# A change to a kernel

A Trainium2 kernel in Tile for eight cores. Each change is traced through the code before it is run; then its result is given, and at the end why.

## The inputs

From the reference program:

~~~python
kernel_name = 'mk_xattn_seq_d1_seqx_r4_661fa9'
~~~

The reference program's inputs, by name, type and shape, before any split over the cores:

~~~text
x: bfloat16 [32, 256, 256]
ctx_768: bfloat16 [32, 256, 192]
L0_xattn_Wq1: bfloat16 [256, 1024]
L0_xattn_Wk1: bfloat16 [256, 1024]
L0_xattn_Wv1: bfloat16 [256, 1024]
L0_xattn_Wo1: bfloat16 [1024, 256]
L0_xattn_bo1: bfloat16 [256]
L0_xattn_Wq2: bfloat16 [256, 1024]
L0_xattn_Wk2: bfloat16 [192, 1024]
L0_xattn_Wv2: bfloat16 [192, 1024]
L0_xattn_Wo2: bfloat16 [1024, 256]
L0_xattn_bo2: bfloat16 [256]
L0_xattn_Wp: bfloat16 [256, 2048]
L0_xattn_bp: bfloat16 [2048]
L0_xattn_W2: bfloat16 [1024, 256]
L0_xattn_b2: bfloat16 [256]
L0_xattn_g1: bfloat16 [256]
L0_xattn_be1: bfloat16 [256]
L0_xattn_g2: bfloat16 [256]
L0_xattn_be2: bfloat16 [256]
L0_xattn_g3: bfloat16 [256]
L0_xattn_be3: bfloat16 [256]
~~~

## The kernel

This version passes the check below.

~~~python
import concourse.bass as bass
from concourse import mybir
from concourse.masks import make_identity
ACT = mybir.ActivationFunctionType
ALU = mybir.AluOpType
F32 = mybir.dt.float32
BF = mybir.dt.bfloat16
NB = 4
H = 16
EPS = 1e-5
P = "L0_xattn_"
GROUPS = ((0, 1, 2), (3, 4, 5), (6, 7))
def input_shard_spec():
    c = ("core_a", "core_b", "hbm")
    return {"x": (c, None, None), "ctx_768": (c, None, None)}
def kernel(tc, ins, outs):
    nc = tc.nc
    out = outs[0]
    pe, act, dve, pool, sp = nc.tensor, nc.scalar, nc.vector, nc.gpsimd, nc.sync
    with (
        tc.block(name="main", schedule_with_timeline_sim=True),
        tc.sbuf_pool(name="const", bufs=1) as cp,
        tc.sbuf_pool(name="work", bufs=2) as wp,
        tc.sbuf_pool(name="att", bufs=2) as ap_,
    ):
        x_sb = cp.tile([128, NB, 2, 256], BF, name="x_sb")
        c_sb = cp.tile([128, NB, 2, 192], BF, name="c_sb")
        def xload(b):
            sp.dma_start(out=x_sb[:, b], in_=ins["x"][b].rearrange("(t p) d -> p t d", p=128))
        def cload(b):
            sp.dma_start(out=c_sb[:, b], in_=ins["ctx_768"][b].rearrange("(t p) d -> p t d", p=128))
        def wload(name, eng, kp=128, split=1):
            w = ins[P + name]
            K, N = w.shape
            t = cp.tile([kp, K // kp, N], BF, name="w_" + name)
            n = N // split
            for s in range(split):
                eng.dma_start(out=t[:, :, s * n:(s + 1) * n],
                              in_=w[:, s * n:(s + 1) * n].rearrange("(k p) n -> p k n", p=kp))
            return t
        def colload(name, n, eng):
            t0 = cp.tile([128, n], BF, name="cb_" + name)
            with nc.allow_non_contiguous_dma(reason="tiny column vectors"):
                eng.dma_start(out=t0[:], in_=ins[P + name][:].rearrange("(k p) -> p k", p=128))
            t = cp.tile([128, n], F32, name="cf_" + name)
            pool.tensor_copy(t[:], t0[:])
            return t
        def rowload(name, eng):
            t = cp.tile([128, 256], BF, name="rb_" + name)
            eng.dma_start(out=t[:], in_=ins[P + name][:].partition_broadcast(128))
            return t
        xload(0)
        g1, be1 = colload("g1", 2, act), colload("be1", 2, act)
        ident = cp.tile([128, 128], BF, name="ident")
        make_identity(nc, ident[:])
        mhalf = cp.tile([128, 2], F32, name="mhalf")
        dve.memset(mhalf[:], -0.5)
        Wq1 = wload("Wq1", act)
        Wk1 = wload("Wk1", sp)
        Wv1 = wload("Wv1", act)
        xload(1)
        cload(0)
        Wk2 = wload("Wk2", sp, 96)
        Wv2 = wload("Wv2", sp, 96)
        Wo1 = wload("Wo1", sp)
        bo1 = rowload("bo1", sp)
        g2, be2 = colload("g2", 2, sp), colload("be2", 2, sp)
        Wq2 = wload("Wq2", sp)
        xload(2)
        cload(1)
        bo2 = rowload("bo2", sp)
        Wo2 = wload("Wo2", sp)
        g3, be3 = colload("g3", 2, sp), colload("be3", 2, sp)
        xload(3)
        cload(2)
        cload(3)
        Wp = wload("Wp", sp)
        W2 = wload("W2", sp)
        bp = colload("bp", 16, sp)
        b2 = rowload("b2", sp)
        evn = [0]
        def evac(o, i):
            evn[0] += 1
            if evn[0] % 2:
                act.copy(o, i)
            else:
                dve.tensor_copy(o, i)
        x1s, x2b = {}, cp.tile([128, NB, 2, 256], F32, name="x2b")
        h3T = cp.tile([128, 2, NB * 256], BF, name="h3T")
        att_in = {}
        with tc.psum_pool(name="ps", bufs=1) as ps:
            def fill(dt=F32):
                return ps.tile([128, 512 if dt == F32 else 1024], dt, name="f", tag="f", bufs=2)
            def layernorm_T(src, g, be, hT, col0):
                mv = wp.tile([128, 2, 2], F32, name="mv", bufs=4)
                for t in range(2):
                    st = wp.tile([128, 6], F32, name="st", bufs=4)
                    dve.bn_stats(st[:], src[:, t])
                    dve.bn_aggr(mv[:, t], st[:])
                ve = wp.tile([128, 2], F32, name="ve", bufs=4)
                rs = wp.tile([128, 2], F32, name="rs", bufs=4)
                pool.tensor_scalar_add(ve[:], mv[:, :, 1], EPS)
                pool.tensor_tensor(rs[:], ve[:], mhalf[:], ALU.pow)
                pt = fill(BF)
                for t in range(2):
                    h = wp.tile([128, 256], BF, name="h", bufs=4)
                    dve.tensor_scalar(h[:], src[:, t], mv[:, t, 0:1], rs[:, t:t + 1], ALU.subtract, ALU.mult)
                    for k in range(2):
                        c0 = k * 256 + t * 128
                        pe.transpose(pt[:, c0:c0 + 128], h[:, k * 128:(k + 1) * 128], ident[:])
                for k in range(2):
                    dve.tensor_scalar(hT[:, k, col0:col0 + 256], pt[:, k * 256:(k + 1) * 256],
                                      g[:, k:k + 1], be[:, k:k + 1], ALU.mult, ALU.add)
            def projT(W, rhs, nk, dst):
                def one(j):
                    pt = fill()
                    for m in range(2):
                        mm = 2 * j + m
                        for k in range(nk):
                            pe.matmul(pt[:, m * 256:(m + 1) * 256], W[:, k, mm * 128:(mm + 1) * 128], rhs[:, k],
                                      start=(k == 0), stop=(k == nk - 1))
                    evac(dst[:, 2 * j:2 * j + 2].rearrange("p a b -> p (a b)"), pt[:])
                return [lambda j=j: one(j) for j in range(4)]
            def projV(W, lhs, nk, dst):
                def one(t, half):
                    pt = fill()
                    for k in range(nk):
                        pe.matmul(pt[:], lhs[:, k, t * 128:(t + 1) * 128], W[:, k, half * 512:(half + 1) * 512],
                                  start=(k == 0), stop=(k == nk - 1))
                    evac(dst[:, t, half * 8:half * 8 + 8, 0:64], pt[:].rearrange("p (h d) -> p h d", d=64))
                return [lambda t=t, half=half: one(t, half) for half in range(2) for t in range(2)]
            def newV(name):
                V = ap_.tile([128, 2, H, 65], BF, name=name)
                pool.memset(V[:, :, :, 64:65], 1.0)
                return V
            def stA(b):
                hT = wp.tile([128, 2, 256], BF, name="hT")
                qT = ap_.tile([128, 8, 256], BF, name="qT")
                kT = ap_.tile([128, 8, 256], BF, name="kT")
                V = newV("V")
                att_in[b, 1] = (qT, kT, V)
                qs, ks, vs = projT(Wq1, hT, 2, qT), projT(Wk1, hT, 2, kT), projV(Wv1, hT, 2, V)
                return [lambda: layernorm_T(x_sb[:, b], g1, be1, hT, 0), qs[0], ks[0], vs[0], vs[1], qs[1], ks[1],
                        qs[2], ks[2], vs[2], vs[3], qs[3], ks[3]]
            def stKV2(b):
                cT = wp.tile([96, 2, 256], BF, name="cT")
                qT = ap_.tile([128, 8, 256], BF, name="qT2")
                kT = ap_.tile([128, 8, 256], BF, name="kT2")
                V = newV("V2")
                att_in[b, 2] = (qT, kT, V)
                def ct():
                    pt = fill(BF)
                    for t in range(2):
                        for k in range(2):
                            c0 = k * 256 + t * 128
                            pe.transpose(pt[0:96, c0:c0 + 128], c_sb[:, b, t, k * 96:(k + 1) * 96], ident[:])
                    dve.tensor_copy(cT[:].rearrange("p a b -> p (a b)"), pt[0:96, 0:512])
                return [ct] + projT(Wk2, cT, 2, kT) + projV(Wv2, cT, 2, V)
            def oproj(oT, Wo, resid, dst):
                pt = fill()
                for qt in range(2):
                    for c in range(8):
                        pe.matmul(pt[:, qt * 256:(qt + 1) * 256], oT[:, c, qt * 128:(qt + 1) * 128], Wo[:, c],
                                  start=(c == 0), stop=(c == 7))
                dve.tensor_tensor(dst.rearrange("p a b -> p (a b)"), pt[:], resid.rearrange("p a b -> p (a b)"), ALU.add)
            def stC(b, oTs):
                def c0():
                    xb = wp.tile([128, 2, 256], F32, name="xb")
                    pool.tensor_tensor(xb[:], x_sb[:, b], bo1[:].unsqueeze(1).broadcast_to([128, 2, 256]), ALU.add)
                    x1 = wp.tile([128, 2, 256], F32, name="x1", bufs=3)
                    x1s[b] = x1
                    oproj(oTs[b, 1], Wo1, xb[:], x1[:])
                h2T = wp.tile([128, 2, 256], BF, name="h2T")
                qT = att_in[b, 2][0]
                return [c0, lambda: layernorm_T(x1s[b][:], g2, be2, h2T, 0)] + projT(Wq2, h2T, 2, qT)
            def stE(b, oTs):
                def e0():
                    x1b = wp.tile([128, 2, 256], F32, name="x1b")
                    pool.tensor_tensor(x1b[:], x1s[b][:], bo2[:].unsqueeze(1).broadcast_to([128, 2, 256]), ALU.add)
                    x2 = wp.tile([128, 2, 256], F32, name="x2")
                    oproj(oTs[b, 2], Wo2, x1b[:], x2[:])
                    layernorm_T(x2[:], g3, be3, h3T, b * 256)
                    pool.tensor_tensor(x2b[:, b], x2[:], b2[:].unsqueeze(1).broadcast_to([128, 2, 256]), ALU.add)
                return [e0]
            def stAtt(b, layer, oTs):
                oT = ap_.tile([128, 8, 256], BF, name="oT")
                oTs[b, layer] = oT
                st = {}
                def unit(grp, gi, p):
                    qT, kT, V = att_in[b, layer]
                    if gi == 0:
                        st["pv"] = [ps.tile([128, 512], F32, name="pv", tag="pv", bufs=2) for _ in range(2)]
                    pv = st["pv"]
                    S = ps.tile([128, 1024], F32, name="s", tag="s", bufs=2)
                    S4 = S[:].rearrange("p (h k q) -> p h k q", h=2, k=2)
                    for kt in range(2):
                        for h in range(2):
                            pe.matmul(S4[:, h, kt], kT[64 * h:64 * h + 64, p, kt * 128:(kt + 1) * 128],
                                      qT[64 * h:64 * h + 64, p], start=True, stop=True)
                    E = ap_.tile([128, 2, 2, 256], BF, name="E", bufs=4)
                    act.activation(E[:].rearrange("p h k q -> p (h k q)"), S[:], ACT.Exp, scale=0.125)
                    for qt in range(2):
                        for h in range(2):
                            c0 = (2 * gi + h) * 65
                            for kt in range(2):
                                pe.matmul(pv[qt][:, c0:c0 + 65], E[:, h, kt, qt * 128:(qt + 1) * 128],
                                          V[:, kt, 2 * p + h], start=(kt == 0), stop=(kt == 1))
                    if gi == len(grp) - 1:
                        n = 2 * len(grp)
                        o = ap_.tile([128, 2, 384], BF, name="o", bufs=3)
                        for qt in range(2):
                            v3 = pv[qt][:, 0:n * 65].rearrange("p (h d) -> p h d", d=65)
                            rc = wp.tile([128, 8], F32, name="rc", bufs=4)
                            dve.reciprocal(rc[:, 0:n], v3[:, :, 64])
                            dve.tensor_tensor(o[:, qt, 0:n * 64].rearrange("p (h d) -> p h d", d=64), v3[:, :, 0:64],
                                              rc[:, 0:n].unsqueeze(2).broadcast_to([128, n, 64]), ALU.mult)
                        pt = fill(BF)
                        for g in range(len(grp)):
                            for qt in range(2):
                                c0 = g * 256 + qt * 128
                                pe.transpose(pt[:, c0:c0 + 128], o[:, qt, g * 128:(g + 1) * 128], ident[:])
                        dve.tensor_copy(oT[:, grp[0]:grp[0] + len(grp)].rearrange("p a b -> p (a b)"), pt[:, 0:n * 128])
                return [lambda grp=grp, gi=gi, p=p: unit(grp, gi, p) for grp in GROUPS for gi, p in enumerate(grp)]
            def weave(units, fills):
                n, done = len(units), 0
                for i, u in enumerate(units):
                    u()
                    want = (len(fills) * (i + 1)) // n
                    for f in fills[done:want]:
                        f()
                    done = want
            oTs = {}
            for f in stA(0):
                f()
            weave(stAtt(0, 1, oTs), stA(1))
            weave(stAtt(1, 1, oTs), stKV2(0) + stC(0, oTs))
            weave(stAtt(0, 2, oTs), stA(2) + stKV2(1)[:1] * 0 + [])
            kv1 = stKV2(1)
            weave(stAtt(2, 1, oTs), stC(1, oTs) + kv1 + stE(0, oTs))
            weave(stAtt(1, 2, oTs), stA(3))
            kv2 = stKV2(2)
            weave(stAtt(3, 1, oTs), stC(2, oTs) + kv2 + stE(1, oTs))
            kv3 = stKV2(3)
            weave(stAtt(2, 2, oTs), stC(3, oTs) + kv3)
            weave(stAtt(3, 2, oTs), stE(2, oTs))
            for f in stE(3, oTs):
                f()
        mine = cp.tile([128, NB, 2, 256], BF, name="mine")
        every = cp.tile([128, 8, NB, 512], BF, name="every")
        with (
            tc.psum_pool(name="ps2", bufs=1, reuse_waits="tile") as ps,
            tc.collective(replica_groups=[list(range(8))], shared_outs=[every[:]], sems=4) as cc,
        ):
            for g in range(2):
                rhs = [h3T[:, k, g * 512:(g + 1) * 512] for k in range(2)]
                fT = ap_.tile([128, 8, 512], BF, name="fT", bufs=1)
                for m in range(8):
                    pg = ps.tile([128, 512], F32, name="pg", bufs=3)
                    pa = ps.tile([128, 512], F32, name="pa", bufs=3)
                    for half, pt in ((1, pg), (0, pa)):
                        mm = m + 8 * half
                        for k in range(2):
                            pe.matmul(pt[:], Wp[:, k, mm * 128:(mm + 1) * 128], rhs[k], start=(k == 0), stop=(k == 1))
                    ge = wp.tile([128, 512], BF, name="ge", bufs=3)
                    act.activation(ge[:], pg[:], ACT.Gelu, bias=bp[:, 8 + m:9 + m])
                    dve.scalar_tensor_tensor(fT[:, m], pa[:], bp[:, m:m + 1], ge[:], ALU.add, ALU.mult)
                for bb in range(2):
                    b = 2 * g + bb
                    pt = ps.tile([128, 512], F32, name="py", bufs=2)
                    for t in range(2):
                        for c in range(8):
                            pe.matmul(pt[:, t * 256:(t + 1) * 256],
                                      fT[:, c, bb * 256 + t * 128:bb * 256 + t * 128 + 128], W2[:, c],
                                      start=(c == 0), stop=(c == 7))
                    dve.tensor_tensor(mine[:, b].rearrange("p a b -> p (a b)"), pt[:],
                                      x2b[:, b].rearrange("p a b -> p (a b)"), ALU.add)
                    cc.remote_dma_broadcast_einops(every[:, :, b], mine[:, b].rearrange("p t d -> p (t d)"),
                                                   remote_sem=cc.sems[b], repeat="R p f -> S p R f")
                    cc.wait_inc(cc.sems[b], 16, acquire=[every[:, :, b]])
                    o4 = out.rearrange("(r b) (t p) d -> b t p r d", b=NB, p=128)
                    e4 = every[:, :, b].rearrange("p r (t d) -> t p r d", t=2)
                    for t in range(2):
                        (sp, act)[t].dma_start(out=o4[b, t], in_=e4[t])
~~~

## The check

Each version is built for the chip and then run in the instruction-level simulator with its race detector on. The run must end, and the outputs must be finite and agree with the reference within bounds. A version can fail by a data race, a semaphore race, a deadlock, NaN or inf, wrong values, a read of memory that it has not written, or a refusal by the build. The simulator fills memory that was never written with NaN and refuses most reads of bytes that still belong to an earlier tile. Tile gives a tile its slot at its first write; tiles of one tag take their slots in the order in which the code first writes them, while other ready work may be reordered; a deadlock over slots is found when the kernel is built.

## Change 1, to the kernel above

~~~diff
--- before.py
+++ after.py
@@ -78,20 +78,20 @@
         W2 = wload("W2", sp)
         bp = colload("bp", 16, sp)
         b2 = rowload("b2", sp)
-        evn = [0]
-        def evac(o, i):
-            evn[0] += 1
-            if evn[0] % 2:
+        x1s = {}
+        xb = cp.tile([128, NB, 2, 256], F32, name="xb")
+        x2b = xb
+        h3T = cp.tile([128, 2, NB * 256], BF, name="h3T")
+        att_in, oTs = {}, {}
+        def evac(o, i, who):
+            if who == "a":
                 act.copy(o, i)
             else:
                 dve.tensor_copy(o, i)
-        x1s, x2b = {}, cp.tile([128, NB, 2, 256], F32, name="x2b")
-        h3T = cp.tile([128, 2, NB * 256], BF, name="h3T")
-        att_in = {}
-        with tc.psum_pool(name="ps", bufs=1) as ps:
+        with tc.psum_pool(name="ps", bufs=1) as ps, tc.manual_schedule(engines={mybir.EngineType.PE}):
             def fill(dt=F32):
                 return ps.tile([128, 512 if dt == F32 else 1024], dt, name="f", tag="f", bufs=2)
-            def layernorm_T(src, g, be, hT, col0):
+            def ln_stats(src):
                 mv = wp.tile([128, 2, 2], F32, name="mv", bufs=4)
                 for t in range(2):
                     st = wp.tile([128, 6], F32, name="st", bufs=4)
@@ -101,151 +101,204 @@
                 rs = wp.tile([128, 2], F32, name="rs", bufs=4)
                 pool.tensor_scalar_add(ve[:], mv[:, :, 1], EPS)
                 pool.tensor_tensor(rs[:], ve[:], mhalf[:], ALU.pow)
+                h = wp.tile([128, 2, 256], BF, name="h", bufs=4)
+                for t in range(2):
+                    dve.tensor_scalar(h[:, t], src[:, t], mv[:, t, 0:1], rs[:, t:t + 1], ALU.subtract, ALU.mult)
+                return h
+            def ln_T(h, g, be, hT, col0):
                 pt = fill(BF)
-                for t in range(2):
-                    h = wp.tile([128, 256], BF, name="h", bufs=4)
-                    dve.tensor_scalar(h[:], src[:, t], mv[:, t, 0:1], rs[:, t:t + 1], ALU.subtract, ALU.mult)
-                    for k in range(2):
+                for k in range(2):
+                    for t in range(2):
                         c0 = k * 256 + t * 128
-                        pe.transpose(pt[:, c0:c0 + 128], h[:, k * 128:(k + 1) * 128], ident[:])
+                        pe.transpose(pt[:, c0:c0 + 128], h[:, t, k * 128:(k + 1) * 128], ident[:])
                 for k in range(2):
                     dve.tensor_scalar(hT[:, k, col0:col0 + 256], pt[:, k * 256:(k + 1) * 256],
                                       g[:, k:k + 1], be[:, k:k + 1], ALU.mult, ALU.add)
-            def projT(W, rhs, nk, dst):
-                def one(j):
+            def projT(W, rhs, dst):
+                def one(j, who):
                     pt = fill()
                     for m in range(2):
                         mm = 2 * j + m
-                        for k in range(nk):
+                        for k in range(2):
                             pe.matmul(pt[:, m * 256:(m + 1) * 256], W[:, k, mm * 128:(mm + 1) * 128], rhs[:, k],
-                                      start=(k == 0), stop=(k == nk - 1))
-                    evac(dst[:, 2 * j:2 * j + 2].rearrange("p a b -> p (a b)"), pt[:])
-                return [lambda j=j: one(j) for j in range(4)]
-            def projV(W, lhs, nk, dst):
-                def one(t, half):
+                                      start=(k == 0), stop=(k == 1))
+                    evac(dst[:, 2 * j:2 * j + 2].rearrange("p a b -> p (a b)"), pt[:], who)
+                return [(0.525, lambda who, j=j: one(j, who)) for j in range(4)]
+            def projV(W, lhs, dst):
+                def one(t, half, who):
                     pt = fill()
-                    for k in range(nk):
+                    for k in range(2):
                         pe.matmul(pt[:], lhs[:, k, t * 128:(t + 1) * 128], W[:, k, half * 512:(half + 1) * 512],
-                                  start=(k == 0), stop=(k == nk - 1))
-                    evac(dst[:, t, half * 8:half * 8 + 8, 0:64], pt[:].rearrange("p (h d) -> p h d", d=64))
-                return [lambda t=t, half=half: one(t, half) for half in range(2) for t in range(2)]
+                                  start=(k == 0), stop=(k == 1))
+                    evac(dst[:, t, half * 8:half * 8 + 8, 0:64], pt[:].rearrange("p (h d) -> p h d", d=64), who)
+                return [(0.525, lambda who, t=t, half=half: one(t, half, who)) for half in range(2) for t in range(2)]
             def newV(name):
                 V = ap_.tile([128, 2, H, 65], BF, name=name)
                 pool.memset(V[:, :, :, 64:65], 1.0)
                 return V
             def stA(b):
+                h = ln_stats(x_sb[:, b])
+                pool.tensor_tensor(xb[:, b, 0], x_sb[:, b, 0], bo1[:], ALU.add)
+                pool.tensor_tensor(xb[:, b, 1], x_sb[:, b, 1], bo1[:], ALU.add)
                 hT = wp.tile([128, 2, 256], BF, name="hT")
                 qT = ap_.tile([128, 8, 256], BF, name="qT")
                 kT = ap_.tile([128, 8, 256], BF, name="kT")
                 V = newV("V")
                 att_in[b, 1] = (qT, kT, V)
-                qs, ks, vs = projT(Wq1, hT, 2, qT), projT(Wk1, hT, 2, kT), projV(Wv1, hT, 2, V)
-                return [lambda: layernorm_T(x_sb[:, b], g1, be1, hT, 0), qs[0], ks[0], vs[0], vs[1], qs[1], ks[1],
-                        qs[2], ks[2], vs[2], vs[3], qs[3], ks[3]]
+                qs, ks, vs = projT(Wq1, hT, qT), projT(Wk1, hT, kT), projV(Wv1, hT, V)
+                return [(0.26, lambda who: ln_T(h, g1, be1, hT, 0))] + qs + ks + vs
             def stKV2(b):
                 cT = wp.tile([96, 2, 256], BF, name="cT")
                 qT = ap_.tile([128, 8, 256], BF, name="qT2")
                 kT = ap_.tile([128, 8, 256], BF, name="kT2")
                 V = newV("V2")
                 att_in[b, 2] = (qT, kT, V)
-                def ct():
+                def ct(who):
                     pt = fill(BF)
                     for t in range(2):
                         for k in range(2):
                             c0 = k * 256 + t * 128
                             pe.transpose(pt[0:96, c0:c0 + 128], c_sb[:, b, t, k * 96:(k + 1) * 96], ident[:])
-                    dve.tensor_copy(cT[:].rearrange("p a b -> p (a b)"), pt[0:96, 0:512])
-                return [ct] + projT(Wk2, cT, 2, kT) + projV(Wv2, cT, 2, V)
-            def oproj(oT, Wo, resid, dst):
+                    evac(cT[:].rearrange("p a b -> p (a b)"), pt[0:96, 0:512], "v")
+                return [(0.26, ct)] + projT(Wk2, cT, kT) + projV(Wv2, cT, V)
+            def oproj(oT, Wo, qt, resid, dst):
                 pt = fill()
-                for qt in range(2):
-                    for c in range(8):
-                        pe.matmul(pt[:, qt * 256:(qt + 1) * 256], oT[:, c, qt * 128:(qt + 1) * 128], Wo[:, c],
-                                  start=(c == 0), stop=(c == 7))
-                dve.tensor_tensor(dst.rearrange("p a b -> p (a b)"), pt[:], resid.rearrange("p a b -> p (a b)"), ALU.add)
-            def stC(b, oTs):
-                def c0():
-                    xb = wp.tile([128, 2, 256], F32, name="xb")
-                    pool.tensor_tensor(xb[:], x_sb[:, b], bo1[:].unsqueeze(1).broadcast_to([128, 2, 256]), ALU.add)
-                    x1 = wp.tile([128, 2, 256], F32, name="x1", bufs=3)
-                    x1s[b] = x1
-                    oproj(oTs[b, 1], Wo1, xb[:], x1[:])
+                for c in range(8):
+                    pe.matmul(pt[:, 0:256], oT[:, c, qt * 128:(qt + 1) * 128], Wo[:, c], start=(c == 0), stop=(c == 7))
+                dve.tensor_tensor(dst[:, qt], pt[:, 0:256], resid[:, qt], ALU.add)
+            def stO1(b):
+                x1 = wp.tile([128, 2, 256], F32, name="x1", bufs=3)
+                hs = {}
+                def o(qt):
+                    oproj(oTs[b, 1], Wo1, qt, xb[:, b], x1)
+                    if qt == 1:
+                        hs["h"] = ln_stats(x1)
+                        x1b = wp.tile([128, 2, 256], F32, name="x1b", bufs=3)
+                        for t in range(2):
+                            pool.tensor_tensor(x1b[:, t], x1[:, t], bo2[:], ALU.add)
+                        x1s[b] = x1b
+                return [(1.05, lambda who: o(0)), (1.05, lambda who: o(1))], hs
+            def stQ2(b, hs):
                 h2T = wp.tile([128, 2, 256], BF, name="h2T")
-                qT = att_in[b, 2][0]
-                return [c0, lambda: layernorm_T(x1s[b][:], g2, be2, h2T, 0)] + projT(Wq2, h2T, 2, qT)
-            def stE(b, oTs):
-                def e0():
-                    x1b = wp.tile([128, 2, 256], F32, name="x1b")
-                    pool.tensor_tensor(x1b[:], x1s[b][:], bo2[:].unsqueeze(1).broadcast_to([128, 2, 256]), ALU.add)
-                    x2 = wp.tile([128, 2, 256], F32, name="x2")
-                    oproj(oTs[b, 2], Wo2, x1b[:], x2[:])
-                    layernorm_T(x2[:], g3, be3, h3T, b * 256)
-                    pool.tensor_tensor(x2b[:, b], x2[:], b2[:].unsqueeze(1).broadcast_to([128, 2, 256]), ALU.add)
-                return [e0]
-            def stAtt(b, layer, oTs):
-                oT = ap_.tile([128, 8, 256], BF, name="oT")
-                oTs[b, layer] = oT
-                st = {}
-                def unit(grp, gi, p):
-                    qT, kT, V = att_in[b, layer]
-                    if gi == 0:
-                        st["pv"] = [ps.tile([128, 512], F32, name="pv", tag="pv", bufs=2) for _ in range(2)]
-                    pv = st["pv"]
-                    S = ps.tile([128, 1024], F32, name="s", tag="s", bufs=2)
-                    S4 = S[:].rearrange("p (h k q) -> p h k q", h=2, k=2)
+                return [(0.26, lambda who: ln_T(hs["h"], g2, be2, h2T, 0))] + projT(Wq2, h2T, att_in[b, 2][0])
+            def stO2(b):
+                x2 = wp.tile([128, 2, 256], F32, name="x2")
+                hs = {}
+                def o(qt):
+                    oproj(oTs[b, 2], Wo2, qt, x1s[b], x2)
+                    if qt == 1:
+                        hs["h"] = ln_stats(x2)
+                        for t in range(2):
+                            pool.tensor_tensor(x2b[:, b, t], x2[:, t], b2[:], ALU.add)
+                return ([(1.05, lambda who: o(0)), (1.05, lambda who: o(1))],
+                        [(0.26, lambda who: ln_T(hs["h"], g3, be3, h3T, b * 256))])
+            def du_S(b, layer, j):
+                qT, kT, V = att_in[b, layer]
+                Es = []
+                Ss = [ps.tile([128, 2, 2, 256], F32, name="s", tag="s", bufs=2) for _ in range(2)]
+                for i, S in enumerate(Ss):
+                    p = 2 * j + i
                     for kt in range(2):
                         for h in range(2):
-                            pe.matmul(S4[:, h, kt], kT[64 * h:64 * h + 64, p, kt * 128:(kt + 1) * 128],
+                            pe.matmul(S[:, h, kt], kT[64 * h:64 * h + 64, p, kt * 128:(kt + 1) * 128],
                                       qT[64 * h:64 * h + 64, p], start=True, stop=True)
+                for S in Ss:
                     E = ap_.tile([128, 2, 2, 256], BF, name="E", bufs=4)
-                    act.activation(E[:].rearrange("p h k q -> p (h k q)"), S[:], ACT.Exp, scale=0.125)
-                    for qt in range(2):
-                        for h in range(2):
-                            c0 = (2 * gi + h) * 65
-                            for kt in range(2):
-                                pe.matmul(pv[qt][:, c0:c0 + 65], E[:, h, kt, qt * 128:(qt + 1) * 128],
-                                          V[:, kt, 2 * p + h], start=(kt == 0), stop=(kt == 1))
-                    if gi == len(grp) - 1:
-                        n = 2 * len(grp)
-                        o = ap_.tile([128, 2, 384], BF, name="o", bufs=3)
-                        for qt in range(2):
-                            v3 = pv[qt][:, 0:n * 65].rearrange("p (h d) -> p h d", d=65)
-                            rc = wp.tile([128, 8], F32, name="rc", bufs=4)
-                            dve.reciprocal(rc[:, 0:n], v3[:, :, 64])
-                            dve.tensor_tensor(o[:, qt, 0:n * 64].rearrange("p (h d) -> p h d", d=64), v3[:, :, 0:64],
-                                              rc[:, 0:n].unsqueeze(2).broadcast_to([128, n, 64]), ALU.mult)
-                        pt = fill(BF)
-                        for g in range(len(grp)):
-                            for qt in range(2):
-                                c0 = g * 256 + qt * 128
-                                pe.transpose(pt[:, c0:c0 + 128], o[:, qt, g * 128:(g + 1) * 128], ident[:])
-                        dve.tensor_copy(oT[:, grp[0]:grp[0] + len(grp)].rearrange("p a b -> p (a b)"), pt[:, 0:n * 128])
-                return [lambda grp=grp, gi=gi, p=p: unit(grp, gi, p) for grp in GROUPS for gi, p in enumerate(grp)]
-            def weave(units, fills):
-                n, done = len(units), 0
-                for i, u in enumerate(units):
-                    u()
-                    want = (len(fills) * (i + 1)) // n
-                    for f in fills[done:want]:
-                        f()
-                    done = want
-            oTs = {}
-            for f in stA(0):
-                f()
-            weave(stAtt(0, 1, oTs), stA(1))
-            weave(stAtt(1, 1, oTs), stKV2(0) + stC(0, oTs))
-            weave(stAtt(0, 2, oTs), stA(2) + stKV2(1)[:1] * 0 + [])
+                    act.activation(E[:].rearrange("p h k q -> p (h k q)"), S[:].rearrange("p h k q -> p (h k q)"),
+                                   ACT.Exp, scale=0.125)
+                    Es.append(E)
+                return Es
+            def du_PV(b, layer, p, E):
+                V = att_in[b, layer][2]
+                pv = ps.tile([128, 512], F32, name="pv", tag="pv", bufs=2)
+                for qt in range(2):
+                    for h in range(2):
+                        c0 = (2 * qt + h) * 65
+                        for kt in range(2):
+                            pe.matmul(pv[:, c0:c0 + 65], E[:, h, kt, qt * 128:(qt + 1) * 128], V[:, kt, 2 * p + h],
+                                      start=(kt == 0), stop=(kt == 1))
+                v3 = pv[:, 0:260].rearrange("p (a d) -> p a d", d=65)
+                rc = wp.tile([128, 4], F32, name="rc", bufs=4)
+                dve.reciprocal(rc[:], v3[:, :, 64])
+                o = ap_.tile([128, 2, 128], BF, name="o", bufs=4)
+                dve.tensor_tensor(o[:].rearrange("p q (h d) -> p (q h) d", d=64), v3[:, :, 0:64],
+                                  rc[:].unsqueeze(2).broadcast_to([128, 4, 64]), ALU.mult)
+                return pv, o
+            def du_T(b, layer, p, pv, o):
+                tt = pv[:, 384:512].bitcast(BF)
+                for qt in range(2):
+                    pe.transpose(tt[:, qt * 128:(qt + 1) * 128], o[:, qt], ident[:])
+                dve.tensor_copy(oTs[b, layer][:, p], tt)
+            fillq = []
+            turn = [0]
+            def take(budget, who):
+                i = 0
+                while fillq and budget > 0.2:
+                    c, f = fillq.pop(0)
+                    f(who[min(i, len(who) - 1)])
+                    budget -= c
+                    i += 1
+            pend = {}
+            def finish_T():
+                if "T" in pend:
+                    for args in pend.pop("T"):
+                        du_T(*args)
+            def du(b, layer, j, rest):
+                per = sum(c for c, _ in fillq) / rest
+                finish_T()
+                Es = du_S(b, layer, j) if b is not None else None
+                prev = pend.pop("E", None)
+                take(per * 0.25, "v")
+                Ts = []
+                if prev:
+                    pb, pl, pj, pE = prev
+                    Ts.append((pb, pl, 2 * pj, *du_PV(pb, pl, 2 * pj, pE[0])))
+                    take(per * 0.25, "v")
+                    Ts.append((pb, pl, 2 * pj + 1, *du_PV(pb, pl, 2 * pj + 1, pE[1])))
+                else:
+                    take(per * 0.25, "v")
+                left = sum(c for c, _ in fillq) - per * (rest - 1)
+                take(left, "a")
+                if Ts:
+                    pend["T"] = Ts
+                if Es:
+                    pend["E"] = (b, layer, j, Es)
+            def slot(b, layer, fills, n=4):
+                fillq.extend(fills)
+                if b is not None:
+                    oTs[b, layer] = ap_.tile([128, 8, 256], BF, name="oT", bufs=3)
+                for j in range(n):
+                    du(b, layer, j, n - j)
+            for i, (c, f) in enumerate(stA(0)):
+                f("av"[i % 2])
+            kv0 = stKV2(0)
+            slot(0, 1, stA(1) + kv0[:5])
+            o10, hs0 = stO1(0)
+            a2 = stA(2)
+            slot(1, 1, kv0[5:6] + o10 + kv0[6:] + a2[:5] + stQ2(0, hs0))
+            o11, hs1 = stO1(1)
+            slot(0, 2, a2[5:6] + o11 + a2[6:] + [])
+            q21 = stQ2(1, hs1) if False else None
             kv1 = stKV2(1)
-            weave(stAtt(2, 1, oTs), stC(1, oTs) + kv1 + stE(0, oTs))
-            weave(stAtt(1, 2, oTs), stA(3))
+            a3 = stA(3)
+            o20, l20 = stO2(0)
+            slot(2, 1, kv1[:1] + o20 + kv1[1:5] + stQ2(1, hs1) + kv1[5:] + l20)
+            o12, hs2 = stO1(2)
             kv2 = stKV2(2)
-            weave(stAtt(3, 1, oTs), stC(2, oTs) + kv2 + stE(1, oTs))
+            slot(1, 2, a3[:2] + o12 + a3[2:] + stQ2(2, hs2))
+            o21, l21 = stO2(1)
+            slot(3, 1, kv2[:2] + o21 + kv2[2:] + l21)
+            o13, hs3 = stO1(3)
             kv3 = stKV2(3)
-            weave(stAtt(2, 2, oTs), stC(3, oTs) + kv3)
-            weave(stAtt(3, 2, oTs), stE(2, oTs))
-            for f in stE(3, oTs):
-                f()
-        mine = cp.tile([128, NB, 2, 256], BF, name="mine")
+            slot(2, 2, kv3[:2] + o13 + kv3[2:] + stQ2(3, hs3))
+            o22, l22 = stO2(2)
+            slot(3, 2, [(0.0, lambda who: None)] + o22 + l22)
+            slot(None, 0, [], 2)
+            finish_T()
+            o23, l23 = stO2(3)
+            for c, f in o23 + l23:
+                f("v")
+        mine = x_sb
         every = cp.tile([128, 8, NB, 512], BF, name="every")
         with (
             tc.psum_pool(name="ps2", bufs=1, reuse_waits="tile") as ps,
~~~

### Trace

1. Hunks in order.
   - `evac` loses its counter and takes `who`. `xb` becomes a const F32 tile [128,4,2,256], and `x2b = xb`.
   - The PSUM pool is opened together with `tc.manual_schedule(engines={mybir.EngineType.PE})`, so PE keeps the written order.
   - `layernorm_T` is split into `ln_stats` (tag `h`, now [128,2,256], bufs 4) and `ln_T` (tag `f`).
   - `projT`, `projV`, `stA` and `stKV2` become (cost, function) pairs. `oproj` handles one `qt`. `stC`/`stE` become `stO1`, `stQ2` and `stO2`.
   - The attention unit becomes `du_S` (tag `s`), `du_PV` (tag `pv`) and `du_T` (a bf16 view of `pv` columns 384:512).
   - `take`, `du` and `slot` replace `weave`. `oT` gets bufs=3.
   - `mine = x_sb`.

2. PSUM space. `f` has 2 slots of one bank (512 fp32, or 1024 bf16 = 2048 bytes). `s` has 2 slots of 4096 bytes, so 4 banks. `pv` has 2 banks. The total is 8 of 8. In `du_S` one matmul writes 256 fp32 columns at offset (2h+kt)*256, which never crosses a bank. Space holds.

3. Does the transpose into `pv` damage live sums? `pv` uses columns 0:260, and `tt` is fp32 columns 384:512, viewed as 256 bf16. The Trainium skill's PSUM page says that a 2-byte transpose clears the bank's written bits and leaves other bytes alone. By then every PV group in that bank has ended, and `o`, which the transpose reads, is computed from those columns. Even runs of 128 on 4-byte boundaries land at their own addresses. Closed by `tt = pv[:, 384:512].bitcast(BF)`.

4. `E` and `pv` slots under fixed PE order. `du` j writes two `E` tiles while the previous two await PV, which makes four against bufs=4. Two `pv` tiles are written per `du`, and `finish_T()` stands at the start of the next `du`, ahead of the next pair. S tiles free through ACT's Exp, which waits on no later PE work. No cycle appears here.

5. `xb` as `x2b`. `stA(b)` writes `xb[:, b]`, `oproj` for layer 1 reads it, and `stO2(b)` writes `x2b[:, b, t]` afterwards. One tile, tracked accesses, separate b indices: the overwrite waits for the read. `mine = x_sb` has the same shape and dtype; its last readers, `ln_stats` and the `xb` additions, are ordered before the final writes through the same tracking. Both close.

6. Who writes all of `oT` before `oproj` reads it? The read is `oT[:, c, qt * 128:(qt + 1) * 128]` for c = 0..7. The only writer is `dve.tensor_copy(oTs[b, layer][:, p], tt)` in `du_T`, one p per call. Running the pipeline for slot (0,1):
   - j=0: S of pairs 0,1; no previous `E`.
   - j=1: S of 2,3; PV of 0,1; `pend["T"]` = 0,1.
   - j=2: transposes of 0,1; S of 4,5; PV of 2,3.
   - j=3: transposes of 2,3; S of 6,7; PV of 4,5; `pend["T"]` = 4,5.
   - Next slot, j=0: transposes of 4,5; S of (1,1); PV of 6 and 7; then `pend["T"] = Ts` for 6,7.
   - Next slot, j=1: `finish_T()` writes `oT[:, 6]` and `oT[:, 7]`.

   So a fill that reads `oTs[0, 1]` must be popped in slot (1,1) at j=1 or later.

7. Is `o10` held until then? The fills are `kv0[5:6] + o10 + kv0[6:] + a2[:5] + stQ2(0, hs0)`. `kv0` has 9 entries: ct, four projT, four projV. Costs:
   - `kv0[5:6]`: 0.525
   - `o10`: 2.10
   - `kv0[6:]`: 1.575
   - `a2[:5]`: 0.26 + 2.10 = 2.36
   - `stQ2`: 2.36

   The sum is 8.92. Could leftovers from slot (0,1) lengthen the queue? At its last `du`, rest=1 and `left` equals the whole remaining sum. `take` stops only at a budget of 0.2 or less, below every cost there, so the queue ends empty.

   At j=0, `per` = 8.92/4 = 2.23 and each quarter is 0.5575. The first `take` pops `kv0[5]`, leaving 0.0325, and stops. After PV of pair 6, the second `take(per * 0.25, "v")` starts at 0.5575 > 0.2 and pops the first entry of `o10`. Then `left` = 7.345 - 6.69 = 0.655, which pops the second. Both run at j=0, before pairs 6 and 7 are transposed.

8. Could a dependency still hold these matmuls back? Tile orders a read after writes already traced. The copies for p=6,7 are traced in the next `du`, so they become writes that follow the read. PE's kept order also puts the c=6 and c=7 matmuls ahead of those transposes. No schedule can place the writes first.

   `oTs[0, 1]` is the first of three `oT` slots, and no earlier tile of that tag exists, so columns p=6,7 are bytes never written. The loop in `oproj` covers c=6 and c=7 unconditionally. This suspicion does not close.

9. Does it recur? Slot (0,2): the costs 0.525 + 2.10 + 3.675 make 6.3, per 1.575, quarter 0.394. The first take pops `a2[5]`, the second pops `o11[0]`, again at j=0, with `oTs[1, 1]` missing 6 and 7. Slot (2,1): sum 9.18, quarter 0.574; the first take pops `kv1[0]` (0.26), leaving 0.314, then pops `o20[0]`. The same misplacement repeats.

   The end of the program differs. `slot(None, 0, [], 2)` runs two empty `du`s, the second of which transposes the last pairs, so `o23` is correctly placed.

10. Remaining places. `pool.tensor_tensor` works on SBUF tiles only. `evac` into `cT` uses DVE. `hs["h"]` is set in `o(1)`, which precedes `ln_T` in the same fill list or stands in the list of an earlier slot, so the name exists at the call. The builder's treatment of `manual_schedule` is not printed; nothing in the lines conflicts with it.

11. Forecast. The fault is certain on every schedule: the first output projection of batch 0 loads `oT[:, 6]` and `oT[:, 7]` as stationary operands one `du` before their copies are issued. Its first form is a read of memory never written. NaN is the second name for the same event. Nothing found earlier stops the build.

Verdict before the run: it reads memory that it has not written, or goes out of bounds (chance of passing: 4 in 100).

### Result

The version read memory that it had not written, or went out of bounds.

~~~text
concourse.bass_interp.WorkerFailure: Worker process crashed during simulation: 1 (exit code 1), 2 (exit code 1), 3 (exit code 1), 4 (exit code 1), 5 (exit code 1), 6 (exit code 1), 7 (exit code 1), 8 (exit code 1)
Worker 1 raised RuntimeError: Attempt to read data for sbuf tensor oT_300 (id: 63) accessed memory that's uninitialized
(The other workers' errors are in this exception's `raised`, and on stderr.)
~~~

## Trying a fix

Steps 6 to 8 found it: `oT_300` in the message is the `oT` whose columns 6 and 7 `oproj` reads at j=0 of the next slot. All seven slots with an `o` list are affected; one gate in `take`, held until j=1, mends them together.

~~~diff
--- before.py
+++ after.py
@@ -178,5 +178,5 @@
                             pool.tensor_tensor(x1b[:, t], x1[:, t], bo2[:], ALU.add)
                         x1s[b] = x1b
-                return [(1.05, lambda who: o(0)), (1.05, lambda who: o(1))], hs
+                return [gate, (1.05, lambda who: o(0)), (1.05, lambda who: o(1))], hs
             def stQ2(b, hs):
                 h2T = wp.tile([128, 2, 256], BF, name="h2T")
@@ -191,5 +191,5 @@
                         for t in range(2):
                             pool.tensor_tensor(x2b[:, b, t], x2[:, t], b2[:], ALU.add)
-                return ([(1.05, lambda who: o(0)), (1.05, lambda who: o(1))],
+                return ([gate, (1.05, lambda who: o(0)), (1.05, lambda who: o(1))],
                         [(0.26, lambda who: ln_T(hs["h"], g3, be3, h3T, b * 256))])
             def du_S(b, layer, j):
@@ -232,7 +232,10 @@
             fillq = []
             turn = [0]
+            gate = (0.0, lambda who: None)
             def take(budget, who):
                 i = 0
                 while fillq and budget > 0.2:
+                    if fillq[0] is gate and turn[0] == 0:
+                        break
                     c, f = fillq.pop(0)
                     f(who[min(i, len(who) - 1)])
@@ -245,4 +248,5 @@
                         du_T(*args)
             def du(b, layer, j, rest):
+                turn[0] = j
                 per = sum(c for c, _ in fillq) / rest
                 finish_T()
~~~

With the gate, every projection is popped at j=1 or later, after `finish_T()` has traced the copies of pairs 6 and 7. The order inside each fill list stays, and the last `left` still empties the queue. No tile or PSUM byte is added. The remaining risk is a fault hidden behind the first: the `V` of batch 2 is memset in the trace before the last reads of `V` of batch 0, though PE does not need it yet. Chance of passing: 77 in 100.

The patched version passed the check.

The run confirms that the gate closes the uninitialized read and that no second fault follows; the patched version was not run on a chip. The patch cures the fault. "every projection is popped at j=1 or later" is too wide: `kv0[5:6]`, a V projection, still pops at j=0, and `o23` is never popped. The gate also holds entries that do not read `oT`: those behind it in the list, such as `kv0[6:]`, wait until j=1 as well.

## Why change 1 failed

A tile must be completely written, in the traced order, before a loop reads all of it. Tile orders a read only behind writes already traced, and the kept PE order adds nothing that could put the later transposes first.

Before the change, each `unit` that closed a group also transposed it and copied it into `oT`. `weave` ran all units of one attention before the next attention's fills, so `stC` and `stE` always followed complete `oT` tiles. The change removed both guarantees: the last pairs cross into the next slot, and only the list order and the cost budget place the projections. On a chip (not run) the code settles it: the projection would multiply stale SBUF bytes, giving wrong results.

The trace in hindsight. The forecast was right. Steps 6 and 7 decided it: the first placed the copies for the last pairs in the second `du`, the other placed `o10` in the first. Step 9 holds as far as it goes, but it names only two further slots; the same arithmetic also pops an output projection at j=0 in slots (1,2), (3,1), (2,2) and (3,2).

The first run settles step 10's doubt about `manual_schedule`: the build accepted it and the run reached the simulator. The pass of the patched version bears out steps 2 to 5 in the check: PSUM space, the transposes into `pv`, the slots of `E` and `pv`, and the reuse of `xb` and `x_sb` brought no further fault.

To carry over. When a change defers a producer by pipeline stages and hands out its consumers from a queue by cost, find the place in the traced order at which the last block is written, compute where the first consumer that reads that block is popped, and check that the write comes first.
